# A change to a kernel

A Trainium2 kernel in raw Bass. Each change is traced through the code before it is run; then its result is given, and at the end why.

## The inputs

From the reference program:

~~~python
kernel_name = 'mk_seq_postln_d1_jaxref_r4_5884d6'
~~~

The reference program's inputs, by name, type and shape:

~~~text
L0_attn_x: float32 [4, 2048, 256]
L0_attn_W_in: float32 [256, 1024]
L0_attn_conv_w: float32 [512, 4]
L0_attn_conv_b: float32 [512]
L0_attn_W_x: float32 [512, 48]
L0_attn_W_dt: float32 [16, 512]
L0_attn_b_dt: float32 [512]
L0_attn_A_log: float32 [512, 16]
L0_attn_D: float32 [512]
L0_attn_W_out: float32 [512, 256]
L0_ffn_w_gate: int32 [768, 256]
L0_ffn_w_up: int32 [768, 256]
L0_ffn_w_down: int32 [256, 768]
~~~

## The kernel

This version passes the check below.

~~~python
from contextlib import ExitStack
import concourse.bass as bass
from concourse import mybir
F32 = mybir.dt.float32
I32 = mybir.dt.int32
ALU = mybir.AluOpType
ACT = mybir.ActivationFunctionType
P = 128
T = 512
TT = T // P
KCONV = 4
HALO = KCONV - 1
LN_EPS = 1e-5
W_SCALE = 1.0 / 127.0
EXP_SET = "natural_log_exp_and_others"
SILU_SET = "silu_and_others"
FILL_AT = {"xin0": (0, 0), "xin1": (1, 2), "yt0": (4,), "yt1": (5,), "yt2": (6,), "xin2": (6, 7), "yt3": (7,),
           "xin3": (8, 8), "conv0": (9, 10, 10, 11), "conv1": (12, 12, 13, 14), "o0": (14, 14, 15, 15),
           "o1": (15, 16, 16, 16), "o2": (16, 17, 17, 17), "o3": (18, 18, 18, 18), "conv2": (19, 19, 20, 21),
           "conv3": (21, 22, 23, 23), "x1t0": (24,), "x1t1": (24,), "res0": (24, 25), "res1": (26, 26),
           "gate0": (27, 28), "gate1": (28, 29), "gate2": (30, 30), "gate3": (31, 32), "gate4": (32, 33),
           "gate5": (34, 34), "res2": (35, 36), "res3": (36, 37), "dtb": (38, 38, 39, 40), "ct": (40, 40, 40, 41),
           "dt0": (41,), "up0": (42, 42), "up1": (43, 44), "up2": (44, 45), "dt1": (46,), "up3": (46, 47),
           "up4": (48, 48), "up5": (49, 50), "dt2": (50,), "down0": (51, 51, 51, 52, 52, 52), "dt3": (53,),
           "down1": (53, 53, 54, 54, 54, 55), "down2": (55, 55, 55, 56, 56, 56), "down3": (57, 57, 57, 57, 58, 58)}
FILLS = list(FILL_AT)
FRONT = ("xin", "conv", "res", "dtb", "ct", "dt")
F_FILLS = [name for name in FILLS if name.rstrip("0123456789") in FRONT]
K_FILLS = [name for name in FILLS if name not in F_FILLS]
NF, NK = len(F_FILLS), len(K_FILLS)
F_AT = {name: n for n, name in enumerate(F_FILLS)}
K_AT = {name: n for n, name in enumerate(K_FILLS)}
FILL_BANKS, HT_BANKS = 3, 3
TURN_AT = (0, 0, 1, 2)
def filled(names, beat):
    return [name for name in names if FILL_AT[name][-1] == beat - 1]
STATS1 = FILL_AT["o3"][-1] + 1
RSTD1, SHIFT1, NORM1 = STATS1 + 1, STATS1 + 2, STATS1 + 3
STATS2 = FILL_AT["down3"][-1] + 1
RSTD2, SHIFT2, NORM2 = STATS2 + 1, STATS2 + 2, STATS2 + 3
SILU_U = FILL_AT["conv3"][-1] + 1
SILU_ZG = max(FILL_AT["res3"][-1], FILL_AT["gate5"][-1]) + 1
AHEAD = 4
DT_LAG = 2
GATE_Y = [FILL_AT[f"yt{m}"][-1] + 2 for m in range(4)]
TIMES_U = [FILL_AT[f"dt{m}"][-1] + 2 + DT_LAG for m in range(4)]
assert NORM2 < 64 and TIMES_U[-1] < 64 and SILU_U + AHEAD + 2 < SILU_ZG
def mamba_swiglu(nc, x, x_t, w_in, conv_w, conv_b, w_x, w_dt, b_dt, a_log, d_skip, w_out, w_gate_t, w_up_t,
                 w_down_t, out):
    rows, DM = x.shape
    DI = w_out.shape[0]
    NS = a_log.shape[1]
    R = w_dt.shape[0]
    HID = w_down_t.shape[0]
    SEQ = 2048
    NCH = rows // T
    PER_SEQ = SEQ // T
    KK, DB, HB = DM // P, DI // P, HID // P
    NH = NS * DB
    NHT = NS * TT
    PIECE = 2
    NB = NS // PIECE
    assert NH == NHT and DB == TT == 4 and KK == 2 and HB == 6 and NS == 16 and R == 16
    DBU = 4
    x_flat = x.rearrange("r d -> (r d)")
    out_flat = out.rearrange("r d -> (r d)")
    xt_v = x_t.rearrange("(k p) s -> p k s", p=P)
    b_rows = nc.dram_tensor("b_rows", [NS, T], F32, kind="Internal").ap()
    with ExitStack() as ctx:
        def sb(name, shape, dt=F32):
            return ctx.enter_context(nc.sbuf_tensor(name, shape, dt))
        def bank(name):
            return ctx.enter_context(nc.psum_tensor(name, [P, T], F32))
        def sem(name):
            return ctx.enter_context(nc.semaphore(name))
        win_s = sb("win_s", [P, KK, 2 * DI])
        wx_s = sb("wx_s", [P, DB, 48])
        wc_s = sb("wc_s", [P, DB, NS])
        wdt_s = sb("wdt_s", [R + 1, DI])
        wout_s = sb("wout_s", [P, DB, DM])
        wg_s = sb("wg_s", [P, KK, HID])
        wu_s = sb("wu_s", [P, KK, HID])
        wd_s = sb("wd_s", [P, HB, DM])
        convw_s = sb("convw_s", [P, DB, KCONV])
        convb_s = sb("convb_s", [P, DB])
        a_s = sb("a_s", [P, DB, NS])
        d_s = sb("d_s", [P, DB])
        diag = sb("diag", [P, DB, KCONV, P])
        ident = sb("ident", [P, P])
        eps_s = sb("eps_s", [P, 1])
        xt_s = sb("xt_s", [P, KK, T])
        xin = sb("xin", [P, DB, HALO + T + HALO])
        u = sb("u", [P, 2, DB, T])
        z = sb("z", [P, 2, DB, T])
        delta = sb("delta", [P, 2, DB, T])
        du = sb("du", [P, 2, DB, T])
        xd = sb("xd", [48, T])
        ct = sb("ct", [P, 2, TT, NS])
        brep = sb("brep", [P, 2, PIECE, T])
        dbu = sb("dbu", [P, DBU, T])
        da_ahead = sb("da_ahead", [P, AHEAD, T])
        h = sb("h", [P, 2, DB, T])
        carry = sb("carry", [P, 2, NS, DB])
        acc = sb("acc", [P, 2, TT, DI])
        kb = sb("kb", [P, HB, T])
        xr = sb("xr", [P, 2, TT, DM])
        x1t = sb("x1t", [P, KK, T])
        bn = sb("bn", [P, TT, 6])
        mean_gap, mean2, sq = sb("mean_gap", [P, TT]), sb("mean2", [P, TT]), sb("sq", [P, TT])
        rstd = sb("rstd", [P, TT])
        nmr = sb("nmr", [P, TT])
        da = [bank(f"da{n}") for n in range(2)]
        ht = [bank(f"ht{n}") for n in range(HT_BANKS)]
        fill_banks = [bank(f"fill{n}") for n in range(FILL_BANKS)]
        win_loaded, conv_loaded, w_loaded = sem("win_loaded"), sem("conv_loaded"), sem("w_loaded")
        ident_zero, ident_ready, tiles_set = sem("ident_zero"), sem("ident_ready"), sem("tiles_set")
        diag_ready, a_exp, a_ready, w_ready = sem("diag_ready"), sem("a_exp"), sem("a_ready"), sem("w_ready")
        da_ready, dbu_ready, h_ready = sem("da_ready"), sem("dbu_ready"), sem("h_ready")
        ht_ready, acc_done = sem("ht_ready"), sem("acc_done")
        carry_saved, carry_reset = sem("carry_saved"), sem("carry_reset")
        xt_loaded, fp_ready, xin_ready = sem("xt_loaded"), sem("fp_ready"), sem("xin_ready")
        res_raw, conv_raw, u_ready, z_ready = sem("res_raw"), sem("conv_raw"), sem("u_ready"), sem("z_ready")
        xd_ready, ct_ready, softplus_step = sem("xd_ready"), sem("ct_ready"), sem("softplus_step")
        delta_ready, du_ready, b_written = sem("delta_ready"), sem("du_ready"), sem("b_written")
        b_loaded = [sem(f"b_loaded{n}") for n in range(2)]
        xr_loaded = [sem(f"xr_loaded{n}") for n in range(2)]
        kp_ready, skip_done = sem("kp_ready"), sem("skip_done")
        y_ready, res1_done, x1t_ready = sem("y_ready"), sem("res1_done"), sem("x1t_ready")
        gate_raw, gate_ready, hid_ready = sem("gate_raw"), sem("gate_ready"), sem("hid_ready")
        res2_done, bn_done, stats_ready = sem("res2_done"), sem("bn_done"), sem("stats_ready")
        stats_step = sem("stats_step")
        rstd_step, nmr_ready, x1_ready = sem("rstd_step"), sem("nmr_ready"), sem("x1_ready")
        o_ready, out_stored = sem("o_ready"), sem("out_stored")
        block = ctx.enter_context(nc.Block())
        def after(eng, semaphore, value):
            if not isinstance(value, int) or value > 0:
                eng.wait_ge(semaphore, value)
        def fill_bank(name):
            return fill_banks[FILLS.index(name) % FILL_BANKS]
        def ahead(beat):
            for start in (SILU_U, SILU_ZG):
                if start < beat <= start + AHEAD:
                    return beat - start - 1
            return None
        def steps(eng, step):
            step(0, 0, None)
            with eng.Fori(0, (NCH - 2) // 2) as j:
                step(2 * j + 1, 1, j)
                step(2 * j + 2, 0, j)
            step(NCH - 1, 1, None)
        @block.sync
        def _(sp):
            def load_xt(token):
                sp.dma_start(xt_s[:, :, :], xt_v[:, :, bass.ds(token, T)]).then_inc(xt_loaded, 16)
            def tokens(flat, start):
                return flat[bass.ds(start, T * DM)].rearrange("(t p d) -> p t d", p=P, t=TT)
            def load_x(c, par):
                sp.dma_start(xr[:, par, :, :], tokens(x_flat, c * (T * DM))).then_inc(xr_loaded[par], 16)
            def write_b(c):
                for half in range(2):
                    after(sp, b_loaded[half], 8 * NB * c)
                after(sp, xd_ready, 2 * c + 2)
                sp.dma_start(b_rows, xd[32:32 + NS, :]).then_inc(b_written, 16)
            def spread_b(c, p, later=0):
                if p == 0:
                    after(sp, b_written, c * 16 + 16 * (later + 1))
                else:
                    after(sp, dbu_ready, c * NH + (later * NH + (p - 1) * PIECE * DB))
                sp.dma_start(brep[:, p % 2, :, :],
                             b_rows[p * PIECE:(p + 1) * PIECE, :].partition_broadcast(P)).then_inc(b_loaded[p % 2], 16)
            load_xt(0)
            sp.dma_start(win_s[:, :, :], w_in.rearrange("(k p) n -> p k n", p=P)).then_inc(win_loaded, 16)
            sp.dma_start(convw_s[:, :, :], conv_w.rearrange("(m p) k -> p m k", p=P)).then_inc(conv_loaded, 16)
            sp.dma_start(convb_s[:, :], conv_b).then_inc(conv_loaded, 16)
            w_x_v = w_x.rearrange("(m p) n -> p m n", p=P)
            sp.dma_start(wx_s[:, :, 0:R], w_x_v[:, :, 0:R]).then_inc(w_loaded, 16)
            sp.dma_start(wx_s[:, :, 32:32 + NS], w_x_v[:, :, R:R + NS]).then_inc(w_loaded, 16)
            sp.dma_start(wc_s[:, :, :], w_x_v[:, :, R + NS:R + 2 * NS]).then_inc(w_loaded, 16)
            sp.dma_start(wdt_s[0:R, :], w_dt).then_inc(w_loaded, 16)
            sp.dma_start(wdt_s[R:R + 1, :], b_dt.rearrange("(a n) -> a n", a=1)).then_inc(w_loaded, 16)
            sp.dma_start(a_s[:, :, :], a_log.rearrange("(m p) n -> p m n", p=P)).then_inc(w_loaded, 16)
            sp.dma_start(d_s[:, :], d_skip).then_inc(w_loaded, 16)
            sp.dma_start(wout_s[:, :, :], w_out.rearrange("(m p) n -> p m n", p=P)).then_inc(w_loaded, 16)
            for tile, w in ((wg_s, w_gate_t), (wu_s, w_up_t), (wd_s, w_down_t)):
                sp.dma_start(tile[:, :, :].bitcast(I32), w.rearrange("(k p) n -> p k n", p=P)).then_inc(w_loaded, 16)
            load_x(0, 0)
            load_x(1, 1)
            after(sp, fp_ready, F_AT["res3"] + 1)
            load_xt(T)
            write_b(0)
            spread_b(0, 0)
            spread_b(0, 1)
            def step(i, par, j):
                first, last = [isinstance(i, int) and i == c for c in (0, NCH - 1)]
                for p in range(2, NB):
                    spread_b(i, p)
                if not last:
                    write_b(i + 1)
                    after(sp, dbu_ready, i * NH + (NB - 1) * PIECE * DB)
                    load_xt((i + 2) % NCH * T)
                    spread_b(i, 0, 1)
                    spread_b(i, 1, 1)
                if not first:
                    sp.wait_ge(o_ready, TT * i)
                    sp.dma_start(tokens(out_flat, (i - 1) * (T * DM)), xr[:, 1 - par, :, :]).then_inc(out_stored, 16)
                if not first and not last:
                    sp.wait_ge(out_stored, 16 * i)
                    load_x(i + 1, 1 - par)
            steps(sp, step)
            after(sp, o_ready, TT * NCH)
            sp.dma_start(tokens(out_flat, (NCH - 1) * T * DM), xr[:, (NCH - 1) % 2, :, :]).then_inc(out_stored, 16)
            sp.wait_ge(xt_loaded, 16 * (NCH + 1))
            sp.wait_ge(out_stored, 16 * NCH)
            sp.wait_ge(b_written, 16 * NCH)
        @block.tensor
        def _(pe):
            taken = {}
            for m in range(4):
                taken[f"xin{m}"] = (xin_ready, DB + 1, m + 2)
                taken[f"conv{m}"] = (conv_raw, DB, m + 1)
                taken[f"res{m}"] = (res_raw, DB, m + 1)
                taken[f"dt{m}"] = (delta_ready, DB, m + 1)
                taken[f"yt{m}"] = (skip_done, DB, m + 1)
                taken[f"o{m}"] = (res1_done, TT, m + 1)
                taken[f"down{m}"] = (res2_done, TT, TT + m + 1)
            taken["dtb"] = (xd_ready, 2, 2)
            taken["ct"] = (ct_ready, 1, 1)
            for k in range(KK):
                taken[f"x1t{k}"] = (x1t_ready, KK, k + 1)
            for m in range(HB):
                taken[f"gate{m}"] = (gate_raw, HB, m + 1)
                taken[f"up{m}"] = (hid_ready, HB, m + 1)
            def wait_bank(i, name):
                n, back_by, seen = FILLS.index(name), 0, False
                while True:
                    n -= FILL_BANKS
                    if n < 0:
                        n = max(k for k in range(len(FILLS)) if (k - n) % FILL_BANKS == 0)
                        back_by += 1
                        if isinstance(i, int) and i - back_by < -1:
                            return
                    front = FILLS[n] in F_FILLS
                    later = (1 if front else -1) - back_by
                    if isinstance(i, int) and not 0 <= i + later < NCH or not front and seen:
                        continue
                    s, per, count = taken[FILLS[n]]
                    pe.wait_ge(s, i * per + (later * per + count))
                    if front or not back_by:
                        return
                    seen = True
            def in_proj(c, name, m, k):
                if k == 0:
                    pe.wait_ge(xt_loaded, 16 * (c + 1))
                    wait_bank(c - 1, name)
                mm = nc.tensor.matmul(fill_bank(name)[:, :], win_s[:, k, m * P:(m + 1) * P], xt_s[:, k, :],
                                      start=(k == 0), stop=(k == KK - 1))
                if k == KK - 1:
                    mm.then_inc(fp_ready, 1)
            def conv(c, name, m, k):
                if k == 0:
                    pe.wait_ge(xin_ready, c * (DB + 1) + m + 2)
                    wait_bank(c - 1, name)
                mm = nc.tensor.matmul(fill_bank(name)[:, :], diag[:, m, k, :], xin[:, m, k:k + T],
                                      start=(k == 0), stop=(k == KCONV - 1))
                if k == KCONV - 1:
                    mm.then_inc(fp_ready, 1)
            def dt_b(c, par, m):
                if m == 0:
                    pe.wait_ge(u_ready, c + 1)
                    wait_bank(c - 1, "dtb")
                mm = nc.tensor.matmul(fill_bank("dtb")[0:48, :], wx_s[:, m, :], u[:, par, m, :],
                                      start=(m == 0), stop=(m == DB - 1))
                if m == DB - 1:
                    mm.then_inc(fp_ready, 1)
            def c_rows(c, par, t):
                if t == 0:
                    wait_bank(c - 1, "ct")
                for m in range(DB):
                    mm = nc.tensor.matmul(fill_bank("ct")[:, t * NS:(t + 1) * NS], u[:, par, m, t * P:(t + 1) * P],
                                          wc_s[:, m, :], start=(m == 0), stop=(m == DB - 1))
                if t == TT - 1:
                    mm.then_inc(fp_ready, 1)
            def dt_proj(c, name, m):
                pe.wait_ge(xd_ready, 2 * c + 1)
                wait_bank(c - 1, name)
                nc.tensor.matmul(fill_bank(name)[:, :], wdt_s[:, m * P:(m + 1) * P], xd[0:R + 1, :],
                                 start=True, stop=True).then_inc(fp_ready, 1)
            def turn_sum(c, name, par, m):
                pe.wait_ge(acc_done, (c + 1) * NHT)
                wait_bank(c + 1, name)
                for t in range(TT):
                    mm = nc.tensor.transpose(fill_bank(name)[:, t * P:(t + 1) * P],
                                             acc[:, par, t, m * P:(m + 1) * P], ident[:, :])
                mm.then_inc(kp_ready, 1)
            def out_proj(c, name, t, m):
                if m == 0:
                    pe.wait_ge(y_ready, (c + 1) * DB)
                    wait_bank(c + 1, name)
                mm = nc.tensor.matmul(fill_bank(name)[:, 0:DM], kb[:, m, t * P:(t + 1) * P], wout_s[:, m, :],
                                      start=(m == 0), stop=(m == DB - 1))
                if m == DB - 1:
                    mm.then_inc(kp_ready, 1)
            def turn_x1(c, name, par, k):
                pe.wait_ge(x1_ready, (c + 1) * TT)
                wait_bank(c + 1, name)
                for t in range(TT):
                    mm = nc.tensor.transpose(fill_bank(name)[:, t * P:(t + 1) * P],
                                             xr[:, par, t, k * P:(k + 1) * P], ident[:, :])
                mm.then_inc(kp_ready, 1)
            def hidden(c, name, w, n, k):
                if k == 0:
                    pe.wait_ge(x1t_ready, (c + 1) * KK)
                    wait_bank(c + 1, name)
                mm = nc.tensor.matmul(fill_bank(name)[:, :], w[:, k, n * P:(n + 1) * P], x1t[:, k, :],
                                      start=(k == 0), stop=(k == KK - 1))
                if k == KK - 1:
                    mm.then_inc(kp_ready, 1)
            def down(c, name, t, n):
                if n == 0:
                    pe.wait_ge(hid_ready, (c + 1) * HB)
                    wait_bank(c + 1, name)
                mm = nc.tensor.matmul(fill_bank(name)[:, 0:DM], kb[:, n, t * P:(t + 1) * P], wd_s[:, n, :],
                                      start=(n == 0), stop=(n == HB - 1))
                if n == HB - 1:
                    mm.then_inc(kp_ready, 1)
            def fill(i, par, beat, front, back):
                for name, beats in FILL_AT.items():
                    if not (front if name in F_FILLS else back):
                        continue
                    kind, n = name.rstrip("0123456789"), int(name[-1]) if name[-1].isdigit() else 0
                    for part, at in enumerate(beats):
                        if at != beat:
                            continue
                        if kind == "xin":
                            in_proj(i + 1, name, n, part)
                        elif kind == "res":
                            in_proj(i + 1, name, DB + n, part)
                        elif kind == "conv":
                            conv(i + 1, name, n, part)
                        elif kind == "dtb":
                            dt_b(i + 1, par, part)
                        elif kind == "ct":
                            c_rows(i + 1, par, part)
                        elif kind == "dt":
                            dt_proj(i + 1, name, n)
                        elif kind == "yt":
                            turn_sum(i - 1, name, par, n)
                        elif kind == "o":
                            out_proj(i - 1, name, n, part)
                        elif kind == "x1t":
                            turn_x1(i - 1, name, par, n)
                        elif kind == "gate":
                            hidden(i - 1, name, wg_s, n, part)
                        elif kind == "up":
                            hidden(i - 1, name, wu_s, n, part)
                        else:
                            down(i - 1, name, n, part)
            def turn(i, q):
                n, t = q // TT, q % TT
                pe.wait_ge(h_ready, i * NH + (n + 1) * DB)
                after(pe, acc_done, i * NHT + ht_before(q) + 1)
                for m in range(DB):
                    mm = nc.tensor.transpose(ht[q % HT_BANKS][:, m * P:(m + 1) * P],
                                             h[:, n % 2, m, t * P:(t + 1) * P], ident[:, :])
                mm.then_inc(ht_ready, 1)
            def ht_before(q):
                return q - HT_BANKS if q >= HT_BANKS else max(p for p in range(NHT) if (p - q) % HT_BANKS == 0) - NHT
            def turns(i, beat):
                n = beat // TT - 1
                for t in range(TT):
                    if TURN_AT[t] == beat % TT:
                        turn(i - 1 if n < 0 else i, (NS - 1 if n < 0 else n) * TT + t)
            pe.wait_ge(win_loaded, 16)
            pe.wait_ge(ident_ready, 1)
            pe.wait_ge(diag_ready, DB * KCONV)
            pe.wait_ge(w_ready, 3)
            for beat in range(NH):
                fill(-1, 0, beat, True, False)
            def step(i, par, j):
                first, last = [isinstance(i, int) and i == c for c in (0, NCH - 1)]
                for beat in range(NH):
                    if not first or beat >= DB:
                        turns(i, beat)
                    fill(i, 1 - par, beat, not last, not first)
            steps(pe, step)
            for beat in range(NH):
                if beat < DB:
                    turns(NCH, beat)
                fill(NCH, (NCH - 1) % 2, beat, False, True)
        @block.scalar
        def _(act):
            def copy(dst, src):
                return nc.scalar.activation(dst, src, ACT.Copy)
            def front(c, par, beat, j):
                if beat == 0:
                    start = T + HALO * (j % 2) if j is not None and par == 0 else T
                    after(act, xin_ready, c * (DB + 1))
                    copy(xin[:, :, 0:HALO], xin[:, :, bass.ds(start, HALO)]).then_inc(xin_ready, 1)
                for name in filled(F_FILLS, beat):
                    m = int(name[-1]) if name[-1].isdigit() else 0
                    b = fill_bank(name)
                    act.wait_ge(fp_ready, c * NF + F_AT[name] + 1)
                    if name[:3] == "xin":
                        act.wait_ge(xin_ready, c * (DB + 1) + 1)
                        copy(xin[:, m, HALO:HALO + T], b[:, :]).then_inc(xin_ready, 1)
                    elif name[:3] == "res":
                        after(act, y_ready, (c - 2) * DB + m + 1)
                        copy(z[:, par, m, :], b[:, :]).then_inc(res_raw, 1)
                    elif name[:4] == "conv":
                        after(act, skip_done, (c - 2) * DB + m + 1)
                        nc.scalar.activation(u[:, par, m, :], b[:, :], ACT.Identity,
                                             bias=convb_s[:, m:m + 1]).then_inc(conv_raw, 1)
                    elif name == "dtb":
                        after(act, b_written, 16 * c)
                        copy(xd[0:R, :], b[0:R, :]).then_inc(xd_ready, 1)
                        copy(xd[32:32 + NS, :], b[32:32 + NS, :]).then_inc(xd_ready, 1)
                    elif name == "ct":
                        copy(ct[:, par, :, :], b[:, 0:TT * NS].rearrange("p (t n) -> p t n", n=NS))\
                            .then_inc(ct_ready, 1)
                    else:
                        d = delta[:, par, m, :]
                        done = (c * DB + m) * 3
                        nc.scalar.activation(d, b[:, :], ACT.Abs).then_inc(softplus_step, 1)
                        act.wait_ge(softplus_step, done + 1)
                        nc.scalar.activation(d, d, ACT.Exp, scale=-1.0).then_inc(softplus_step, 1)
                        act.wait_ge(softplus_step, done + 2)
                        nc.scalar.activation(d, d, ACT.Ln, bias=1.0).then_inc(softplus_step, 1)
            def silu_u(c, par):
                nc.scalar.preload_act_table_set(SILU_SET)
                act.wait_ge(conv_raw, (c + 1) * DB)
                nc.scalar.activation(u[:, par, :, :], u[:, par, :, :], ACT.Silu).then_inc(u_ready, 1)
                nc.scalar.preload_act_table_set(EXP_SET)
            def silu_zg(c_front, c_back, par):
                nc.scalar.preload_act_table_set(SILU_SET)
                if c_back is not None:
                    act.wait_ge(gate_raw, (c_back + 1) * HB)
                    nc.scalar.activation(kb[:, :, :], kb[:, :, :], ACT.Silu).then_inc(gate_ready, 1)
                if c_front is not None:
                    act.wait_ge(res_raw, (c_front + 1) * DB)
                    nc.scalar.activation(z[:, par, :, :], z[:, par, :, :], ACT.Silu).then_inc(z_ready, 1)
                nc.scalar.preload_act_table_set(EXP_SET)
            def reciprocal_std(c, which):
                if which:
                    act.wait_ge(x1_ready, TT * (c + 1))
                elif isinstance(c, int):
                    after(act, o_ready, TT * c)
                act.wait_ge(stats_ready, 2 * c + which + 1)
                nc.scalar.activation(rstd[:, :], sq[:, :], ACT.Ln, bias=eps_s[:, 0:1], scale=1.0 / DM).then_inc(rstd_step, 1)
                act.wait_ge(rstd_step, 2 * (2 * c + which) + 1)
                nc.scalar.activation(rstd[:, :], rstd[:, :], ACT.Exp, scale=-0.5).then_inc(rstd_step, 1)
            def normalise(c, par, which, done):
                act.wait_ge(nmr_ready, 2 * c + which + 1)
                for t in range(TT):
                    nc.scalar.activation(xr[:, par, t, :], xr[:, par, t, :], ACT.Identity, bias=nmr[:, t:t + 1],
                                         scale=rstd[:, t:t + 1]).then_inc(done, 1)
            def back(c, par, beat):
                for name in filled(K_FILLS, beat):
                    n = int(name[-1])
                    b = fill_bank(name)
                    if name[:3] == "x1t":
                        act.wait_ge(kp_ready, c * NK + K_AT[name] + 1)
                        copy(x1t[:, n, :], b[:, :]).then_inc(x1t_ready, 1)
                    elif name[:4] == "gate":
                        act.wait_ge(kp_ready, c * NK + K_AT[name] + 1)
                        copy(kb[:, n, :], b[:, :]).then_inc(gate_raw, 1)
                for which, (rstd_at, norm_at, done) in enumerate(((RSTD1, NORM1, x1_ready), (RSTD2, NORM2, o_ready))):
                    if beat == rstd_at:
                        reciprocal_std(c, which)
                    if beat == norm_at:
                        normalise(c, par, which, done)
            def exp(i, par, beat):
                n, m = beat // DB, beat % DB
                if n == 0:
                    act.wait_ge(delta_ready, i * DB + m + 1)
                slot = ahead(beat)
                if slot is None:
                    dst, used = da[beat % 2], beat - 2
                    while ahead(used) is not None:
                        used -= 2
                else:
                    dst = da_ahead[:, slot, :]
                    used = (SILU_U if beat > SILU_ZG else SILU_ZG - NH) + 1 + slot
                after(act, h_ready, i * NH + used + 1)
                nc.scalar.activation(dst[:, :], delta[:, par, m, :], ACT.Exp, scale=a_s[:, m, n:n + 1])\
                    .then_inc(da_ready, 1)
            nc.scalar.preload_act_table_set(EXP_SET)
            act.wait_ge(w_loaded, 16 * 11)
            nc.scalar.activation(a_s[:, :, :], a_s[:, :, :], ACT.Exp).then_inc(a_exp, 1)
            act.wait_ge(conv_loaded, 32)
            act.wait_ge(tiles_set, 5)
            for beat in range(NH):
                front(0, 0, beat, None)
                if beat == SILU_U:
                    silu_u(0, 0)
                if beat == SILU_ZG:
                    silu_zg(0, None, 0)
            act.wait_ge(a_ready, 1)
            def step(i, par, j):
                first, last = [isinstance(i, int) and i == c for c in (0, NCH - 1)]
                for beat in range(NH):
                    if ahead(beat) is None:
                        exp(i, par, beat)
                    if not first:
                        back(i - 1, 1 - par, beat)
                    if not last:
                        front(i + 1, 1 - par, beat, j)
                    if beat in (SILU_U, SILU_ZG):
                        for b in range(beat + 1, beat + 1 + AHEAD):
                            exp(i, par, b)
                    if beat == SILU_U and not last:
                        silu_u(i + 1, 1 - par)
                    if beat == SILU_ZG:
                        silu_zg(None if last else i + 1, None if first else i - 1, 1 - par)
            steps(act, step)
            for beat in range(NH):
                back(NCH - 1, (NCH - 1) % 2, beat)
                if beat == SILU_ZG:
                    silu_zg(None, NCH - 1, 0)
        @block.gpsimd
        def _(pool):
            nc.gpsimd.memset(ident[:, :], 0.0).then_inc(ident_zero, 1)
            pool.wait_ge(ident_zero, 1)
            nc.gpsimd.affine_select(out=ident[:, :], in_=ident[:, :], compare_op=ALU.not_equal, fill=1.0, base=0,
                                    pattern=[[-1, P]], channel_multiplier=1).then_inc(ident_ready, 1)
            def times_u(c, par, m):
                if m == 0:
                    pool.wait_ge(u_ready, c + 1)
                pool.wait_ge(delta_ready, c * DB + m + 1)
                nc.gpsimd.tensor_tensor(du[:, par, m, :], delta[:, par, m, :], u[:, par, m, :], ALU.mult)\
                    .then_inc(du_ready, 1)
            def gate_y(c, par, m):
                if m == 0:
                    pool.wait_ge(z_ready, c + 1)
                pool.wait_ge(skip_done, c * DB + m + 1)
                nc.gpsimd.tensor_tensor(kb[:, m, :], kb[:, m, :], z[:, par, m, :], ALU.mult).then_inc(y_ready, 1)
            def times_b(i, par, beat):
                n, m = beat // DB, beat % DB
                if n == 0:
                    pool.wait_ge(du_ready, i * DB + m + 1)
                if n % PIECE == 0 and m == 0:
                    piece = n // PIECE
                    pool.wait_ge(b_loaded[piece % 2], 8 * NB * i + 16 * (piece // 2 + 1))
                after(pool, h_ready, i * NH + beat + 1 - DBU)
                nc.gpsimd.tensor_tensor(dbu[:, beat % DBU, :], du[:, par, m, :],
                                        brep[:, n // PIECE % 2, n % PIECE, :], ALU.mult).then_inc(dbu_ready, 1)
            for m in range(DB):
                times_u(0, 0, m)
            def step(i, par, j):
                first, last = [isinstance(i, int) and i == c for c in (0, NCH - 1)]
                for beat in range(NH):
                    times_b(i, par, beat)
                    if not first and beat in GATE_Y:
                        gate_y(i - 1, 1 - par, GATE_Y.index(beat))
                    if not last and beat in TIMES_U:
                        times_u(i + 1, 1 - par, TIMES_U.index(beat))
            steps(pool, step)
            for m in range(DB):
                gate_y(NCH - 1, (NCH - 1) % 2, m)
        @block.vector
        def _(dve):
            def front(c, par, beat):
                for name in filled(F_FILLS, beat - DT_LAG):
                    if name[:2] == "dt" and name != "dtb":
                        n, m = F_AT[name], int(name[-1])
                        dve.wait_ge(fp_ready, c * NF + n + 1)
                        dve.wait_ge(softplus_step, (c * DB + m + 1) * 3)
                        d = delta[:, par, m, :]
                        nc.vector.scalar_tensor_tensor(out=d, in0=fill_bank(name)[:, :], scalar=0.0, in1=d, op0=ALU.max,
                                                       op1=ALU.add).then_inc(delta_ready, 1)
            def residual(c, par, name, done):
                n, t = K_AT[name], int(name[-1])
                dve.wait_ge(kp_ready, c * NK + n + 1)
                nc.vector.tensor_tensor(xr[:, par, t, :], fill_bank(name)[:, 0:DM], xr[:, par, t, :], ALU.add)\
                    .then_inc(done, 1)
            def statistics(c, par, which, done):
                if which:
                    dve.wait_ge(nmr_ready, 2 * c + 1)
                for t in range(TT):
                    dve.wait_ge(done, (c + which) * TT + t + 1)
                    nc.vector.bn_stats(bn[:, t, :], xr[:, par, t, :]).then_inc(bn_done, 1)
                base = 4 * (2 * c + which)
                dve.wait_ge(bn_done, base + TT)
                nc.vector.tensor_tensor(mean_gap[:, :], bn[:, :, 1], bn[:, :, 4], ALU.subtract).then_inc(stats_step, 1)
                nc.vector.tensor_tensor(mean2[:, :], bn[:, :, 1], bn[:, :, 4], ALU.add).then_inc(stats_step, 1)
                nc.vector.tensor_tensor(sq[:, :], bn[:, :, 2], bn[:, :, 5], ALU.add).then_inc(stats_step, 1)
                dve.wait_ge(stats_step, base + 1)
                nc.vector.scalar_tensor_tensor(out=mean_gap[:, :], in0=mean_gap[:, :], scalar=DM / 4.0,
                                               in1=mean_gap[:, :], op0=ALU.mult, op1=ALU.mult).then_inc(stats_step, 1)
                dve.wait_ge(stats_step, base + 4)
                nc.vector.tensor_tensor(sq[:, :], sq[:, :], mean_gap[:, :], ALU.add).then_inc(stats_ready, 1)
            def shift(c, which):
                dve.wait_ge(rstd_step, 2 * (2 * c + which + 1))
                nc.vector.scalar_tensor_tensor(out=nmr[:, :], in0=mean2[:, :], scalar=-0.5, in1=rstd[:, :],
                                               op0=ALU.mult, op1=ALU.mult).then_inc(nmr_ready, 1)
            def back(c, par, beat):
                for name in filled(K_FILLS, beat):
                    n, m = K_AT[name], int(name[-1])
                    if name[:2] == "yt":
                        dve.wait_ge(kp_ready, c * NK + n + 1)
                        nc.vector.scalar_tensor_tensor(out=kb[:, m, :], in0=u[:, par, m, :], scalar=d_s[:, m:m + 1],
                                                       in1=fill_bank(name)[:, :], op0=ALU.mult, op1=ALU.add)\
                            .then_inc(skip_done, 1)
                    elif name[:2] == "up":
                        dve.wait_ge(gate_ready, c + 1)
                        dve.wait_ge(kp_ready, c * NK + n + 1)
                        nc.vector.tensor_tensor(kb[:, m, :], fill_bank(name)[:, :], kb[:, m, :], ALU.mult)\
                            .then_inc(hid_ready, 1)
                    elif name[0] == "o":
                        if m == 0:
                            dve.wait_ge(xr_loaded[par], 8 * (c - par) + 16)
                        residual(c, par, name, res1_done)
                    elif name[:4] == "down":
                        residual(c, par, name, res2_done)
                if beat == STATS1:
                    statistics(c, par, 0, res1_done)
                if beat == SHIFT1:
                    shift(c, 0)
                if beat == STATS2:
                    statistics(c, par, 1, res2_done)
                if beat == SHIFT2:
                    shift(c, 1)
            def scan(i, beat):
                n, m = beat // DB, beat % DB
                slot = ahead(beat)
                dve.wait_ge(da_ready, i * NH + beat + 1)
                dve.wait_ge(dbu_ready, i * NH + beat + 1)
                after(dve, ht_ready, i * NHT + (n - 1) * TT)
                after(dve, carry_saved, i * NS + n - 1)
                nc.vector.tensor_tensor_scan(h[:, n % 2, m, :], da[beat % 2][:, :] if slot is None
                                             else da_ahead[:, slot, :], dbu[:, beat % DBU, :],
                                             carry[:, 1, n, m:m + 1], ALU.mult, ALU.add).then_inc(h_ready, 1)
            def save_carry(i, n):
                dve.wait_ge(h_ready, i * NH + (n + 1) * DB)
                nc.vector.tensor_copy(carry[:, 1, n, :], h[:, n % 2, :, T - 1]).then_inc(carry_saved, 1)
            def sum_states(i, par, q):
                n, t = q // TT, q % TT
                g = i * NHT + q
                dve.wait_ge(ht_ready, g + 1)
                c_col = ct[:, par, t, n:n + 1]
                if n == 0:
                    dve.wait_ge(ct_ready, i + 1)
                    ins = nc.vector.tensor_scalar(acc[:, par, t, :], ht[q % HT_BANKS][:, :], c_col, None, ALU.mult)
                else:
                    dve.wait_ge(acc_done, g + 1 - TT)
                    ins = nc.vector.scalar_tensor_tensor(out=acc[:, par, t, :], in0=ht[q % HT_BANKS][:, :], scalar=c_col,
                                                         in1=acc[:, par, t, :], op0=ALU.mult, op1=ALU.add)
                ins.then_inc(acc_done, 1)
            nc.vector.memset(carry[:, :, :, :], 0.0).then_inc(tiles_set, 1)
            nc.vector.memset(xin[:, :, T:T + 2 * HALO], 0.0).then_inc(tiles_set, 1)
            nc.vector.memset(xd[0:32, :], 1.0).then_inc(tiles_set, 1)
            nc.vector.memset(wx_s[:, :, R:32], 0.0).then_inc(tiles_set, 1)
            nc.vector.memset(eps_s[:, :], LN_EPS).then_inc(tiles_set, 1)
            nc.vector.memset(bn[:, :, :], 0.0).then_inc(res2_done, TT)
            dve.wait_ge(res2_done, TT)
            dve.wait_ge(tiles_set, 5)
            dve.wait_ge(ident_ready, 1)
            dve.wait_ge(conv_loaded, 32)
            for m in range(DB):
                for k in range(KCONV):
                    nc.vector.tensor_scalar(diag[:, m, k, :], ident[:, :], convw_s[:, m, k:k + 1], None, ALU.mult)\
                        .then_inc(diag_ready, 1)
            dve.wait_ge(w_loaded, 16 * 11)
            for w in (wg_s, wu_s, wd_s):
                nc.vector.tensor_scalar(w[:, :, :], w[:, :, :].bitcast(I32), W_SCALE, None, ALU.mult)\
                    .then_inc(w_ready, 1)
            dve.wait_ge(a_exp, 1)
            nc.vector.tensor_scalar(a_s[:, :, :], a_s[:, :, :], -1.0, None, ALU.mult).then_inc(a_ready, 1)
            for beat in range(NH):
                front(0, 0, beat)
            def step(i, par, j):
                first = isinstance(i, int) and i == 0
                if not first:
                    save_carry(i - 1, NS - 1)
                if j is not None and par == 0:
                    dve.wait_ge(carry_saved, i * NS)
                    nc.vector.tensor_copy(carry[:, 1, :, :], carry[:, bass.ds((j + 1) % 2, 1), :, :])\
                        .then_inc(carry_reset, 1)
                    dve.wait_ge(carry_reset, j + 1)
                for beat in range(NH):
                    scan(i, beat)
                    if beat >= DB and beat % DB == 1:
                        save_carry(i, beat // DB - 1)
                    if beat > DB:
                        sum_states(i, par, beat - DB - 1)
                    elif not first:
                        sum_states(i - 1, 1 - par, NHT - DB - 1 + beat)
                    if not first:
                        back(i - 1, 1 - par, beat)
                    if not isinstance(i, int) or i < NCH - 1:
                        front(i + 1, 1 - par, beat)
            steps(dve, step)
            for q in range(NHT - DB - 1, NHT):
                sum_states(NCH - 1, (NCH - 1) % 2, q)
            for beat in range(NH):
                back(NCH - 1, (NCH - 1) % 2, beat)
def kernel(L0_attn_x, L0_attn_W_in, L0_attn_conv_w, L0_attn_conv_b, L0_attn_W_x, L0_attn_W_dt, L0_attn_b_dt,
           L0_attn_A_log, L0_attn_D, L0_attn_W_out, L0_ffn_w_gate, L0_ffn_w_up, L0_ffn_w_down):
    import numpy as np
    import concourse.bacc as bacc
    from concourse import mybir as mb
    from concourse.bass_utils import run_bass_kernel_spmd
    x = np.ascontiguousarray(L0_attn_x)
    rows = x.reshape(-1, x.shape[-1])
    arrays = {
        "x": rows, "x_t": np.ascontiguousarray(rows.T),
        "w_in": L0_attn_W_in, "conv_w": L0_attn_conv_w, "conv_b": np.asarray(L0_attn_conv_b).reshape(-1, P).T, "w_x": L0_attn_W_x,
        "w_dt": L0_attn_W_dt, "b_dt": L0_attn_b_dt, "a_log": L0_attn_A_log, "d_skip": np.asarray(L0_attn_D).reshape(-1, P).T,
        "w_out": L0_attn_W_out,
        "w_gate_t": np.asarray(L0_ffn_w_gate).T, "w_up_t": np.asarray(L0_ffn_w_up).T,
        "w_down_t": np.asarray(L0_ffn_w_down).T,
    }
    arrays = {name: np.ascontiguousarray(a) for name, a in arrays.items()}
    nc = bacc.Bacc("TRN2", target_bir_lowering=False, num_devices=1)
    args = [nc.dram_tensor(name, a.shape, mb.dt.from_np(a.dtype), kind="ExternalInput").ap()
            for name, a in arrays.items()]
    out = nc.dram_tensor("out", rows.shape, mb.dt.from_np(rows.dtype), kind="ExternalOutput").ap()
    mamba_swiglu(nc, *args, out)
    result = run_bass_kernel_spmd(nc, [arrays], core_ids=[0])
    return result.results[0]["out"].reshape(x.shape)
~~~

## The check

Each version is built for the chip and then run in the instruction-level simulator with its race detector on. The run must end, and the outputs must be finite and agree with the reference within bounds. A version can fail by a data race, a semaphore race, a deadlock, NaN or inf, wrong values, a read of memory that it has not written, or a refusal by the build. The simulator fills memory that was never written with NaN and refuses most reads of bytes that still belong to an earlier tile.

## Change 1, to the kernel above

~~~diff
--- before.py
+++ after.py
@@ -17,11 +17,11 @@
 FILL_AT = {"xin0": (0, 0), "xin1": (1, 2), "yt0": (4,), "yt1": (5,), "yt2": (6,), "xin2": (6, 7), "yt3": (7,),
            "xin3": (8, 8), "conv0": (9, 10, 10, 11), "conv1": (12, 12, 13, 14), "o0": (14, 14, 15, 15),
            "o1": (15, 16, 16, 16), "o2": (16, 17, 17, 17), "o3": (18, 18, 18, 18), "conv2": (19, 19, 20, 21),
-           "conv3": (21, 22, 23, 23), "x1t0": (24,), "x1t1": (24,), "res0": (24, 25), "res1": (26, 26),
-           "gate0": (27, 28), "gate1": (28, 29), "gate2": (30, 30), "gate3": (31, 32), "gate4": (32, 33),
-           "gate5": (34, 34), "res2": (35, 36), "res3": (36, 37), "dtb": (38, 38, 39, 40), "ct": (40, 40, 40, 41),
-           "dt0": (41,), "up0": (42, 42), "up1": (43, 44), "up2": (44, 45), "dt1": (46,), "up3": (46, 47),
-           "up4": (48, 48), "up5": (49, 50), "dt2": (50,), "down0": (51, 51, 51, 52, 52, 52), "dt3": (53,),
+           "conv3": (21, 22, 23, 23), "x1t0": (24,), "x1t1": (24,), "res0": (24, 25), "gate0": (26, 26),
+           "gate1": (27, 28), "gate2": (28, 29), "gate3": (30, 30), "gate4": (31, 32), "gate5": (32, 33),
+           "res1": (34, 34), "res2": (35, 36), "dtb": (36, 37, 38, 38), "ct": (39, 39, 39, 39), "dt0": (40,),
+           "up0": (40, 41), "up1": (42, 42), "up2": (43, 44), "dt1": (44,), "up3": (45, 46), "up4": (46, 47),
+           "up5": (48, 48), "dt2": (49,), "res3": (50, 50), "down0": (51, 51, 51, 52, 52, 52), "dt3": (53,),
            "down1": (53, 53, 54, 54, 54, 55), "down2": (55, 55, 55, 56, 56, 56), "down3": (57, 57, 57, 57, 58, 58)}
 FILLS = list(FILL_AT)
 FRONT = ("xin", "conv", "res", "dtb", "ct", "dt")
@@ -32,19 +32,23 @@
 K_AT = {name: n for n, name in enumerate(K_FILLS)}
 FILL_BANKS, HT_BANKS = 3, 3
 TURN_AT = (0, 0, 1, 2)
-def filled(names, beat):
-    return [name for name in names if FILL_AT[name][-1] == beat - 1]
-STATS1 = FILL_AT["o3"][-1] + 1
-RSTD1, SHIFT1, NORM1 = STATS1 + 1, STATS1 + 2, STATS1 + 3
-STATS2 = FILL_AT["down3"][-1] + 1
+ACT_LAG, DVE_LAG, POOL_LAG = 3, 1, 5
+def filled(names, beat, lag):
+    return [name for name in names if FILL_AT[name][-1] == beat - lag]
+STATS1 = FILL_AT["o3"][-1] + DVE_LAG
+RSTD1, SHIFT1, NORM1 = STATS1 + ACT_LAG, STATS1 + 2, STATS1 + 2 + ACT_LAG
+STATS2 = FILL_AT["down3"][-1] + DVE_LAG
 RSTD2, SHIFT2, NORM2 = STATS2 + 1, STATS2 + 2, STATS2 + 3
-SILU_U = FILL_AT["conv3"][-1] + 1
-SILU_ZG = max(FILL_AT["res3"][-1], FILL_AT["gate5"][-1]) + 1
+SILU_U = FILL_AT["conv3"][-1] + ACT_LAG
+SILU_G = FILL_AT["gate5"][-1] + ACT_LAG
+SILU_Z = FILL_AT["res3"][-1] + ACT_LAG
 AHEAD = 4
-DT_LAG = 2
-GATE_Y = [FILL_AT[f"yt{m}"][-1] + 2 for m in range(4)]
-TIMES_U = [FILL_AT[f"dt{m}"][-1] + 2 + DT_LAG for m in range(4)]
-assert NORM2 < 64 and TIMES_U[-1] < 64 and SILU_U + AHEAD + 2 < SILU_ZG
+SILUS = sorted((SILU_U, SILU_Z, SILU_G))
+DT_LAG = 3
+GATE_Y = [FILL_AT[f"yt{m}"][-1] + DVE_LAG + POOL_LAG for m in range(4)]
+TIMES_U = [min(60 + m, FILL_AT[f"dt{m}"][-1] + DT_LAG + POOL_LAG) for m in range(4)]
+assert NORM2 < 64 and all(b - a > AHEAD + 1 for a, b in zip(SILUS, SILUS[1:]))
+assert max(FILL_AT[f"dt{m}"][-1] for m in range(4)) + DT_LAG < 64
 def mamba_swiglu(nc, x, x_t, w_in, conv_w, conv_b, w_x, w_dt, b_dt, a_log, d_skip, w_out, w_gate_t, w_up_t,
                  w_down_t, out):
     rows, DM = x.shape
@@ -138,7 +142,7 @@
         def fill_bank(name):
             return fill_banks[FILLS.index(name) % FILL_BANKS]
         def ahead(beat):
-            for start in (SILU_U, SILU_ZG):
+            for start in SILUS:
                 if start < beat <= start + AHEAD:
                     return beat - start - 1
             return None
@@ -396,7 +400,7 @@
                     start = T + HALO * (j % 2) if j is not None and par == 0 else T
                     after(act, xin_ready, c * (DB + 1))
                     copy(xin[:, :, 0:HALO], xin[:, :, bass.ds(start, HALO)]).then_inc(xin_ready, 1)
-                for name in filled(F_FILLS, beat):
+                for name in filled(F_FILLS, beat, ACT_LAG):
                     m = int(name[-1]) if name[-1].isdigit() else 0
                     b = fill_bank(name)
                     act.wait_ge(fp_ready, c * NF + F_AT[name] + 1)
@@ -430,14 +434,15 @@
                 act.wait_ge(conv_raw, (c + 1) * DB)
                 nc.scalar.activation(u[:, par, :, :], u[:, par, :, :], ACT.Silu).then_inc(u_ready, 1)
                 nc.scalar.preload_act_table_set(EXP_SET)
-            def silu_zg(c_front, c_back, par):
+            def silu_g(c):
                 nc.scalar.preload_act_table_set(SILU_SET)
-                if c_back is not None:
-                    act.wait_ge(gate_raw, (c_back + 1) * HB)
-                    nc.scalar.activation(kb[:, :, :], kb[:, :, :], ACT.Silu).then_inc(gate_ready, 1)
-                if c_front is not None:
-                    act.wait_ge(res_raw, (c_front + 1) * DB)
-                    nc.scalar.activation(z[:, par, :, :], z[:, par, :, :], ACT.Silu).then_inc(z_ready, 1)
+                act.wait_ge(gate_raw, (c + 1) * HB)
+                nc.scalar.activation(kb[:, :, :], kb[:, :, :], ACT.Silu).then_inc(gate_ready, 1)
+                nc.scalar.preload_act_table_set(EXP_SET)
+            def silu_z(c, par):
+                nc.scalar.preload_act_table_set(SILU_SET)
+                act.wait_ge(res_raw, (c + 1) * DB)
+                nc.scalar.activation(z[:, par, :, :], z[:, par, :, :], ACT.Silu).then_inc(z_ready, 1)
                 nc.scalar.preload_act_table_set(EXP_SET)
             def reciprocal_std(c, which):
                 if which:
@@ -454,7 +459,7 @@
                     nc.scalar.activation(xr[:, par, t, :], xr[:, par, t, :], ACT.Identity, bias=nmr[:, t:t + 1],
                                          scale=rstd[:, t:t + 1]).then_inc(done, 1)
             def back(c, par, beat):
-                for name in filled(K_FILLS, beat):
+                for name in filled(K_FILLS, beat, ACT_LAG):
                     n = int(name[-1])
                     b = fill_bank(name)
                     if name[:3] == "x1t":
@@ -479,7 +484,8 @@
                         used -= 2
                 else:
                     dst = da_ahead[:, slot, :]
-                    used = (SILU_U if beat > SILU_ZG else SILU_ZG - NH) + 1 + slot
+                    window = SILUS.index(beat - slot - 1)
+                    used = (SILUS[window - 1] - (0 if window else NH)) + 1 + slot
                 after(act, h_ready, i * NH + used + 1)
                 nc.scalar.activation(dst[:, :], delta[:, par, m, :], ACT.Exp, scale=a_s[:, m, n:n + 1])\
                     .then_inc(da_ready, 1)
@@ -492,8 +498,8 @@
                 front(0, 0, beat, None)
                 if beat == SILU_U:
                     silu_u(0, 0)
-                if beat == SILU_ZG:
-                    silu_zg(0, None, 0)
+                if beat == SILU_Z:
+                    silu_z(0, 0)
             act.wait_ge(a_ready, 1)
             def step(i, par, j):
                 first, last = [isinstance(i, int) and i == c for c in (0, NCH - 1)]
@@ -504,18 +510,20 @@
                         back(i - 1, 1 - par, beat)
                     if not last:
                         front(i + 1, 1 - par, beat, j)
-                    if beat in (SILU_U, SILU_ZG):
+                    if beat in SILUS:
                         for b in range(beat + 1, beat + 1 + AHEAD):
                             exp(i, par, b)
                     if beat == SILU_U and not last:
                         silu_u(i + 1, 1 - par)
-                    if beat == SILU_ZG:
-                        silu_zg(None if last else i + 1, None if first else i - 1, 1 - par)
+                    if beat == SILU_Z and not last:
+                        silu_z(i + 1, 1 - par)
+                    if beat == SILU_G and not first:
+                        silu_g(i - 1)
             steps(act, step)
             for beat in range(NH):
                 back(NCH - 1, (NCH - 1) % 2, beat)
-                if beat == SILU_ZG:
-                    silu_zg(None, NCH - 1, 0)
+                if beat == SILU_G:
+                    silu_g(NCH - 1)
         @block.gpsimd
         def _(pool):
             nc.gpsimd.memset(ident[:, :], 0.0).then_inc(ident_zero, 1)
@@ -559,7 +567,7 @@
         @block.vector
         def _(dve):
             def front(c, par, beat):
-                for name in filled(F_FILLS, beat - DT_LAG):
+                for name in filled(F_FILLS, beat, DT_LAG):
                     if name[:2] == "dt" and name != "dtb":
                         n, m = F_AT[name], int(name[-1])
                         dve.wait_ge(fp_ready, c * NF + n + 1)
@@ -593,7 +601,7 @@
                 nc.vector.scalar_tensor_tensor(out=nmr[:, :], in0=mean2[:, :], scalar=-0.5, in1=rstd[:, :],
                                                op0=ALU.mult, op1=ALU.mult).then_inc(nmr_ready, 1)
             def back(c, par, beat):
-                for name in filled(K_FILLS, beat):
+                for name in filled(K_FILLS, beat, DVE_LAG):
                     n, m = K_AT[name], int(name[-1])
                     if name[:2] == "yt":
                         dve.wait_ge(kp_ready, c * NK + n + 1)
~~~

### Trace

1. The diff, hunk by hunk.
- `FILL_AT`: the gates move ahead of `res1`; `res3` moves from beats (36, 37) to (50, 50); `dtb` becomes (36, 37, 38, 38), with `ct`, `dt*` and `up*` earlier. This touches the three fill banks, the counts on `fp_ready`, and reads of `xt_s`, `x1t` and `kb`.
- Constants: consumer lags `ACT_LAG` 3, `DVE_LAG` 1, `POOL_LAG` 5, `DT_LAG` 3; new `RSTD1`, `NORM1`, `SILU_G`, `SILU_Z`, `TIMES_U`, `GATE_Y`.
- `ahead`: three windows over `da_ahead`.
- ACT `front` and `back` use lag 3.
- `silu_zg` splits into `silu_g` (`kb`, `gate_ready`) and `silu_z` (`z`, `z_ready`).
- `exp`: new `used` for `da_ahead`.
- ACT prologue, step and tail call the split functions.
- DVE `front` and `back` pass their lags.
- The SP block is not changed.

2. Constants. STATS1 = 19, RSTD1 = 22, SHIFT1 = 21, NORM1 = 24. STATS2..NORM2 = 59, 60, 61, 62. SILU_U = 26, SILU_G = 36, SILU_Z = 53, so the gaps are 10 and 17, above 5. TIMES_U = [48, 52, 57, 61], GATE_Y = [10, 11, 12, 13]. The last dt beat on DVE is 53+3 = 56 < 64. All asserts hold.

3. Does SHIFT1 at beat 21, ahead of RSTD1 at 22, hang? DVE 21 waits on `rstd_step` after scan 21. ACT reaches 22 through `exp(22)`, which needs scan 20 only, and `stats_ready` comes from DVE 19. ACT runs `reciprocal_std` and DVE goes on. NORM1 at ACT 24 needs `nmr_ready` from DVE 21. It closes.

4. `da_ahead`. Windows are 27-30, 37-40 and 54-57. For window 0, `used = 53 - 64 + 1 + slot = -10 + slot`, the previous chunk's beat 54+slot. Window 1 gives 27+slot and window 2 gives 37+slot. These are the true last users, and `after(act, h_ready, ...)` waits for their scans. For bank da, beat 31 steps back 29, 27, 25, which is correct. The emission order 26, 27..30, 31 keeps `da_ready` in beat order.

5. Fill order. The indices are: 16 x1t0, 17 x1t1, 18 res0, 19-24 gate0-5, 25 res1, 26 res2, 27 dtb, 28 ct, 29 dt0, 30-32 up0-2, 33 dt1, 34-36 up3-5, 37 dt2, 38 res3, 39 down0, 40 dt3, 41-43 down1-3. F completions run 25, 34, 36, 38, 39, 40, 44, 49, 50, 53, so they rise in F_AT order. The K completions rise too.

6. Do the bank waits deadlock under lag 3? ACT beat B needs scan B-2, hence DVE work through B-3, hence at most PE fills of B-4. Among the tight cases are these.
- res0 at PE 24 waits for conv3, consumed at ACT 26. That needs scan 24, and the sum at DVE 23 needs PE turns of beat 21 or so. Open.
- gate0 at 26 waits for x1t at ACT 27.
- dt0 and up0 at 40 wait for dtb at ACT 41.
- up2 at 43 waits for dt0 at DVE 43, whose `back` needs up1, finished at PE 42.
- down1 at 53 waits for res3 at ACT 53.
- down3 at 57 waits for dt3 at DVE 56, whose `back` needs down1, finished at 55.

No cycle is found. Across steps the last three indices remain downs, so `wait_bank` meets `res2_done` first and then a front fill. For i = 1 the down2 value is 4 - 8 + 7 = 3, covered by the preset of 4.

7. The `silu` split. `silu_g` at ACT 36 follows gate5's copy (33+3) and waits on `gate_raw`. up0 on DVE 42 waits on `gate_ready`. `silu_z` at 53 follows res3's copy, since `front` precedes it, and waits on `res_raw`. gate_y reads `z` after `z_ready`. Writes to `z` wait on `y_ready`. These close.

8. `xin`, `u`, `kb`, `du`. The halo copy follows ACT's consumption of conv3. u's overwrite waits on `skip_done`. kb's gate copies wait for a `kp_ready` that comes after the out_proj reads. `times_u` waits on `delta_ready` and `u_ready`. They close.

9. `xt_s`. `res3` now reads it late: `nc.tensor.matmul(fill_bank(name)[:, :], win_s[...], xt_s[:, k, :], ...)` at PE beat 50. Who overwrites it? SP does, in `step`: `write_b(i + 1)`, then `after(sp, dbu_ready, i * NH + (NB - 1) * PIECE * DB)`, then `load_xt((i + 2) % NCH * T)`. The tile has one buffer. Which wait orders that DMA write after the read by chunk i+1's res3?
- `write_b(i+1)` waits on `xd_ready` ≥ 2(i+1)+2. That is dtb's copy on ACT, after `fp_ready` ≥ (i+1)*NF + F_AT["dtb"] + 1. Before the change res3 (37) preceded dtb (38), so this wait covered res3. Now dtb ends at PE 38 and res3 runs at 50, so it covers only xin and res0-res2.
- The `b_loaded` waits in `write_b` concern `brep` DMAs issued from SP. They rest on `dbu_ready` values up to i*64+48.

10. Does `dbu_ready` ≥ i*64 + 56 cover it? It means `times_b` through beat 55. `times_b(55)` waits on `h_ready` ≥ i*64 + 52, so scans 0..51.
- Before scan 51, DVE has run `sum_states` through beat 50: q = 45, n = 11, t = 1, whose transpose is at PE beat 48, before the fills of 48. `back(49)` needs up5, which ends at PE 48. `back(50)` has no fill with last beat 49 in K. `front` at 47 needed dt1 (44); dt2 is only at DVE 52.
- `da_ready` for beat 51 puts ACT past beat 50. Its fronts there cover last beats up to 47, and res3 is consumed at 53.
- Scan 51 waits on `ht_ready` ≥ i*NHT + 44, older still.
- On Pool, `times_u` at 52 waits for dt1. The dt2 one is at 57, after beat 55.

The chain therefore reaches PE beat 48 at most. The res3 matmuls at beat 50 are not in it.

11. Is there another path from res3 to this load? The `fp_ready` wait with `F_AT["res3"] + 1` stands only before the first `load_xt(T)`, where it is still right. `o_ready` and `out_stored` waits come after the load in `step`. `spread_b` waits are on `b_written` and `dbu_ready`. None of those before the load follows res3 of chunk i+1. In step 0, chunk 1's res3 read and the load of chunk 2 are already unordered; a middle step is the same, and the load in step NCH-2 also. Only the last step has no such load. The Trainium skill states that engines run their own streams and synchronise only through semaphores, so program position does not order SP against PE.

12. Weighing. Banks, slots, counts and progress close. The fault is the write of `xt_s` by `load_xt` against the matmul reads of res3, left without an order once res3 moved behind dtb to beat 50. Timing may leave the values right, since the load follows Pool beat 55, but a race detector should report accesses that no semaphore orders. No earlier fault was found. The forecast is a data race on `xt_s`, first in step 0.

Verdict before the run: it fails with a data race (chance of passing: 6 in 100).

### Result

The version failed with a data race.

~~~text
RaceCondition: Single-core race (core 0)
WRITE(xt_s) without proper synchronization with prior op READ(xt_s) which is PE instruction #302, but this WRITE is only synchronized with PE instructions through #292. The current op is SDMA packets on HWDGE queue of SP (qSPDynamicHW) engines 0,1,2,3,4,5,6,7,8,9,10,11,12,13,14,15 (#28 on engine 0).
Prior Instruction I-735 :  PE Matmult wait:S[delta_ready]>=5 out=[dt.float32@fill2_set:[[512, 128], [1, 512]]] in=[dt.float32@xt_s_set:[[1024, 128], [1, 512]], dt.float32@win_s_set+896:[[2048, 128], [1, 128]]] start_tensor_calc=True stop_tensor_calc=False tile_size=(128, 128) tile_position=(0, 0) 
Current Instruction I-93 :  SP DMACopy wait:S[dbu_ready]>=56 out=[dt.float32@xt_s_set:[[1024, 128], [512, 2], [1, 512]]] in=[dt.float32@x_t_set+1024:[[8192, 128], [1048576, 2], [1, 512]]] queue=qSPDynamicHW mode=Copy oob_is_err=True cce_op=AluOpType.bypass single_packet=False ant_dge_precooked=True  update:S[xt_loaded]+=16
~~~

## Trying a fix

Steps 9 to 11 found this. Offset 896 is column block 7, hence `res3`; `delta_ready`>=5 and source offset 1024 place chunk 1's read against chunk 2's load in step 0. `dbu_ready`>=56 reaches PE #292, not #302. SP needs `fp_ready` through `res3` before each loop load.

~~~diff
--- before.py
+++ after.py
@@ -202,4 +202,5 @@
                     write_b(i + 1)
                     after(sp, dbu_ready, i * NH + (NB - 1) * PIECE * DB)
+                    after(sp, fp_ready, (i + 1) * NF + (F_AT["res3"] + 1))
                     load_xt((i + 2) % NCH * T)
                     spread_b(i, 0, 1)
~~~

The count belongs to the closing matmul of chunk i+1's `res3`, and every earlier read of `xt_s` precedes it on PE. The `dbu_ready` wait stays, because `spread_b(i, 0, 1)` needs it for `brep`. PE beat 50 needs no DMA that SP issues behind the new wait, so no cycle appears. Later `fp_ready` increments follow the counted ones. The residual risk is a second fault among the new lags that the race hid. Chance of passing: 86 in 100.

The patched version passed the check.

The pass bears out the cause: the wait cures the fault, since the load now follows the last matmul that reads the old `xt_s`. The patched version was not run on a chip. The `spread_b` calls behind that load now stand behind the same wait, which the race did not ask of them. "SP needs `fp_ready`" is too strong: `res3` placed before `dtb` in `FILL_AT`, as in the first kernel, would give the order too.

## Why change 1 failed

A load into a single-buffered tile whose last reader runs on another engine needs a wait that reaches that reader. Before the change `res3` ended ahead of `dtb` on PE, so the `xd_ready` wait in `write_b` protected it.

The rule comes from the message and the code. The Trainium skill's architecture page says that unsynced access to the same memory is a real hazard, so a chip could feed `res3` the next tokens. Whether its timing would do so was not run.

The trace in hindsight. The forecast was right. Step 10 decided it, by bounding the `dbu_ready` chain at PE beat 48; step 9 found the reader and the load, and step 11 excluded other waits.

Step 1 is false in a detail: "`ct`, `dt*` and `up*` earlier" includes `dt3`, which stays at (53,). Nothing rested on it.

Step 6's "Open" on `res0` and its "No cycle is found" were not settled by the failing run, which stopped at the race. The patched version keeps every beat and lag of the change and ends, so in the simulator no cycle stops that schedule. No second fault showed.

To carry over. When a fill is moved later in a hand-placed schedule, list each buffer it reads, and follow the waits before that buffer's next overwrite back to the last instruction of the reading engine that they imply. The moved read must lie at or before that instruction, or the overwrite needs a further wait on the read or on something ordered after it.
